# A change to a kernel

A Trainium2 kernel in raw Bass for eight cores. Each change is traced through the code before it is run; then its result is given, and at the end why.

## The inputs

The reference program's inputs, by name, type and shape, before any split over the cores:

~~~text
L0_attn_hidden_states: float32 [8, 2048, 2048]
L0_attn_Wq: float32 [2048, 2048]
L0_attn_Wk: float32 [2048, 2048]
L0_attn_Wv: float32 [2048, 2048]
L0_attn_Wb: float32 [2048, 2048]
L0_attn_Wo: float32 [2048, 2048]
L0_ffn_W_g: float32 [8192, 2048]
L0_ffn_W_u: float32 [8192, 2048]
L0_ffn_W_d: float32 [2048, 8192]
~~~

## The kernel

This version passes the check below. Parts that the changes do not touch are left out, as marked.

~~~python
import contextlib
import numpy as np
import concourse.bass as bass
import concourse.mybir as mybir
from concourse.bass_utils import run_bass_kernel_spmd
F32 = mybir.dt.float32
F16 = mybir.dt.float16
BF16 = mybir.dt.bfloat16
F8 = mybir.dt.float8e4
AF = mybir.ActivationFunctionType
ALU = mybir.AluOpType
AX = mybir.AxisListType
S = 2048
D = 2048
FH = 8192
LN_EPS = 1e-5
RMS_EPS = 1e-8
MAGIC = 12582912.0
PSCALE = 2.0 ** -18
STEPS = 32
BLOCKS = [b // 2 + 8 * (b % 2) for b in range(16)]
GROUPS = [(0, 0, 0), (0, 1, 0), (0, 0, 1), (0, 1, 1)]
GROUPS += [(hp, m, nt) for hp in range(1, 32) for m in (0, 1) for nt in (0, 1)]
LAST_GROUP = {2 * hp + m: g for g, (hp, m, nt) in enumerate(GROUPS)}
SIGNS = {0: [(1, q) for q in range(4)], 3: [(2, q) for q in range(4)]}
SIGNS.update({g: [(g // 2 + 1, 2 * (g % 2)), (g // 2 + 1, 2 * (g % 2) + 1)] for g in range(4, 126)})
QORDER = (2, 3, 0, 1)
SLOTS = {4 + 7 * k + i // 2: [(2 * k + (i + j) // 4, (i + j) % 4) for j in (0, 1)]
         for k in range(16) for i in (0, 2, 4, 6)}
OUTER_P = (0, 1, 5, 4, 6, 2, 3)
OUTER_W = (0, 2, 5, 4, 3, 1, 6)
OUTER_ADD = ((), ("u1",), ("u1",), ("u2",), ("v",), ("v", "u2"), ("u3",))
OUTER_TO = (("u1",), ("h11",), ("u2",), ("v",), (), ("h22", "u3"), ())
OUTER_END = {1: (0, 0), 4: (0, 1), 5: (1, 1), 6: (1, 0)}
ROWS = (4, 6)
INNER = (("a11", 0, False), ("a12", 4, False), ("s2", 0, True), ("a21", 0, True), ("s1", 4, False),
         ("a12", 0, False), ("a22", 4, False))
W_ORDER = (0, 4, 1, 2, 3)
TILES = ((0, 0), (1, 1), (0, 1), (1, 0))
RING = 12
def result_table():
    out, n_slot, n_x, stored, count = [], 0, 0, {}, [0] * 16
    loaded, user = [0] * 8, [None] * 8
    for o in range(7):
        for k in range(16):
            nt, dn = TILES[k // 4]
            i = 16 * o + k
            r = dict(o=o, k=k, nt=nt, dn=dn, j=k % 4, slots=[], adds=[], x=None, free=[])
            for _ in range(max(1, len(OUTER_TO[o]))):
                if o in ROWS and k >= 12:
                    slot = k
                else:
                    slot = n_slot % RING
                    n_slot += 1
                r["slots"].append(slot)
                r["free"].append(count[slot])
            for m, name in enumerate(OUTER_ADD[o]):
                u = (2 * k + m) % 8 if len(OUTER_ADD[o]) == 2 else k % 4
                loaded[u] += 1
                left = count[8 + u] if u >= 4 else 0
                r["adds"].append(dict(u=u, nth=loaded[u], user=user[u], left=left, name=name,
                                      stored=stored[name, nt, dn, k % 4]))
                user[u] = i
            if o in OUTER_END:
                r["x"] = n_x
                n_x += 1
            for name, slot in zip(OUTER_TO[o], r["slots"]):
                count[slot] += 1
                stored[name, nt, dn, k % 4] = (slot, count[slot])
            if o in ROWS:
                count[r["slots"][0]] += 1
            r["y"] = list(count)
            out.append(r)
    return out, stored
RESULTS, STORED = result_table()
def build():
    nc = bass.Bass("TRN2", target_bir_lowering=False)
    def dram(name, shape, dt, kind="Internal"):
        return nc.dram_tensor(name, shape, dt, kind=kind).ap()
    x_h = dram("x", [S, D], F32, "ExternalInput")
    xt_h = dram("xt", [4, 128, 16, 512], F32, "ExternalInput")
    wa_h = dram("wa", [8, 128, 16384], F32, "ExternalInput")
    wo_h = dram("wo", [128, 16, 2048], F32, "ExternalInput")
    wgu_h = dram("wgu", [64, 4, 128, 1024], F32, "ExternalInput")
    wd_h = dram("wd", [32, 4, 128, 1024], F32, "ExternalInput")
    cst_h = dram("cst", [128, 512], F32, "ExternalInput")
    y_h = dram("y", [S, D], F32, "ExternalOutput")
    so = dram("so", [16, 128, 16, 128], BF16)
    x1d = dram("x1d", [S, D], F32)
    pod = dram("pod", [7, 2, 128, 32, 512], F16)
    tbd = dram("tbd", [7, 7, 128, 16, 512], F8)
    acc = {n: dram(n, [2, 4, 128, 1024], F32) for n in ("u1", "u2", "u3", "v", "h11", "h22")}
    with contextlib.ExitStack() as stack:
        def sem(name):
            return stack.enter_context(nc.semaphore(name))
        def psum(name):
            return stack.enter_context(nc.psum_tensor(name, [128, 512], F32))
        def place(parts):
            out = {}
            with contextlib.ExitStack() as phase:
                for name, shape, dt in parts:
                    out[name] = phase.enter_context(nc.sbuf_tensor(name, shape, dt))
            return out
        pb = [psum(f"pb{i}") for i in range(8)]
        identf = stack.enter_context(nc.sbuf_tensor("identf", [128, 128], F32))
        onesf = stack.enter_context(nc.sbuf_tensor("onesf", [128, 128], F32))
        ident16 = stack.enter_context(nc.sbuf_tensor("ident16", [128, 128], F16))
        identb = stack.enter_context(nc.sbuf_tensor("identb", [128, 128], BF16))
        dq = stack.enter_context(nc.sbuf_tensor("dq", [128, 16], F32))
        cons = stack.enter_context(nc.sbuf_tensor("cons", [128, 4], F32))
        sm = stack.enter_context(nc.sbuf_tensor("sm", [128, 2, 40], F32))
        diag = stack.enter_context(nc.sbuf_tensor("diag", [128, 128], F32))
        mask = stack.enter_context(nc.sbuf_tensor("mask", [128, 256], F32))
        mv = stack.enter_context(nc.sbuf_tensor("mv", [128, 16, 2], F32))
        fin = stack.enter_context(nc.sbuf_tensor("fin", [128, 3, 16], F32))
        dsc = stack.enter_context(nc.sbuf_tensor("dsc", [128, 16], F32))
        eps_ln, eps_rms, magic = cons[:, 0:1], cons[:, 1:2], cons[:, 2:3]
        A = place([(f"x_fm{t}", [128, 16, 512], BF16) for t in range(4)]
                  + [(f"wset{i}", [128, 16384], BF16) for i in range(2)]
                  + [("qk", [128, 2, 2, 2, 512], BF16), ("k_tok", [128, 2, 4, 256], BF16),
                     ("u_tok", [128, 2, 4, 256], BF16), ("sig", [128, 2, 256], F32), ("att", [128, 2, 256], BF16),
                     ("state", [128, 2, 256], BF16), ("o_sb", [128, 2, 4, 256], BF16), ("wds", [128, 3, 1024], F32),
                     ("tb", [128, 4, 7, 1024], F8), ("ts", [128, 3, 7, 512], F8)])
        x_fm = [A[f"x_fm{t}"] for t in range(4)]
        wset = [A[f"wset{i}"] for i in range(2)]
        qk, k_tok, u_tok, sig, att = A["qk"], A["k_tok"], A["u_tok"], A["sig"], A["att"]
        state, o_sb, wds, tb, ts = A["state"], A["o_sb"], A["wds"], A["tb"], A["ts"]
        F = place([("_f0", [128, 16, 512], BF16), ("wqs", [128, 4096], F32), ("xs", [128, 16, 512], F32),
# ... lines 129 to 131 left out
        B = place([("wo_hi", [128, 8, 2048], BF16), ("xo0", [128, 4, 8, 512], F16), ("wo_lo", [128, 8, 2048], BF16),
# ... lines 133 to 139 left out
        C = place([("xt0", [128, 4, 8, 512], F16), ("_xo0", [128, 4, 8, 512], F16), ("xt1", [128, 2, 8, 512], F16),
# ... lines 141 to 145 left out
        def xop(nt, k):
            if k < 4:
                return xo[nt][:, k, :, :]
            if nt == 0:
                return C["xt0"][:, k - 4, :, :]
            return C["xt0"][:, 3, :, :] if k == 4 else C["xt1"][:, k - 5, :, :]
        E = place([("pa0", [128, 16, 512], F16), ("wb0", [128, 16, 512], F8), ("wb1", [128, 16, 512], F8),
# ... lines 153 to 160 left out
        L = place([("hrow", [128, 4, 1024], F32), ("_l1", [128, 2, 16, 512], F8), ("_l2", [128, 3, 16, 512], F16),
# ... lines 162 to 217 left out
        a_sum = sem("a_sum")
        pm = sem("pm")
        rc = sem("rc")
        cv = sem("cv")
        gm = sem("gm")
        sl = sem("sl")
        pv = sem("pv")
        p_out = [sem(f"p_out{i}") for i in range(2)]
        pa_in = [sem(f"pa_in{i}") for i in range(6)]
        wb_in = [sem(f"wb_in{i}") for i in range(5)]
        p31_in = [sem(f"p31_in{i}") for i in range(2)]
        s_sum = sem("s_sum")
        iv_mm = sem("iv_mm")
# ... lines 231 to 245 left out
        PLACE = []
        pl = dict(a11=0, a12=1, a21=2, a22=3, s1=4, s2=5)
        for _ in range(7):
            PLACE.append(pl)
            pl = dict(a11=pl["a11"], a12=pl["s2"], a21=pl["a21"], a22=pl["s1"], s1=pl["a12"], s2=pl["a22"])
        def p_place(o, name):
            return pa[PLACE[o][name]]
        def p_loaded(e, o, name):
            k = PLACE[o][name]
            n = sum(PLACE[i][a] == k for i in range(o + 1) for a in ("a11", "a12", "a21", "a22"))
            e.wait_ge(pa_in[k], 16 * n)
        def blk_of(r):
            return OUTER_END[r["o"]][0] * 8 + r["nt"] * 4 + r["j"]
        def result_place(slot):
            return ct[:, slot, :] if slot < RING else uld[:, slot - 8, :]
        def row_tiles(o, i):
            return [r for r in RESULTS[16 * o:16 * o + 16] if (r["nt"], r["j"]) == (i // 4, i % 4)]
        X_USE = [i for i, r in enumerate(RESULTS) if r["x"] is not None]
        def sync_program(e):
            e.dma_start(mask[:, :], cst_h[:, 0:256]).then_inc(cst_in, 16)
            e.dma_start(identf[:, :], cst_h[:, 256:384]).then_inc(cst_in, 16)
            for i in range(4):
                e.dma_start(xs[:, 4 * i:4 * i + 4, :], xt_h[0, :, 4 * i:4 * i + 4, :]).then_inc(xs_in[i], 16)
                e.dma_start(wqs[:, 1024 * i:1024 * (i + 1)], wa_h[0, :, 1024 * i:1024 * (i + 1)]).then_inc(wqs_in[i], 16)
            for i in range(2):
                e.dma_start(ks[:, 2048 * i:2048 * (i + 1)], wa_h[0, :, 4096 + 2048 * i:4096 + 2048 * (i + 1)]
                            ).then_inc(ks_in[i], 16)
            for i in range(4):
                e.dma_start(vbs[:, 2048 * i:2048 * (i + 1)], wa_h[0, :, 8192 + 2048 * i:8192 + 2048 * (i + 1)]
                            ).then_inc(vbs_in[i], 16)
            for i in range(4):
                e.wait_ge(x_cast, i + 1)
                e.dma_start(xs[:, 4 * i:4 * i + 4, :], xt_h[1, :, 4 * i:4 * i + 4, :]).then_inc(xs_in[i], 16)
            def load_wds(i):
                if i >= 128:
                    return
                if i >= 3:
                    e.wait_ge(wd_sgn, i - 2)
                e.dma_start(wds[:, i % 3, :], wd_h[i // 4, i % 4, :, :]).then_inc(wds_in[i % 3], 16)
            def store_so(s):
                hg, t = s // 4, s % 4
                e.wait_ge(o_ev, 4 * (s + 1))
                dst = so[t * 4:(t + 1) * 4, :, hg * 2:(hg + 1) * 2, :].transpose([1, 0, 2, 3]).rearrange(
                    "p c h j -> p c (h j)")
                e.dma_start(dst, o_sb[:, s % 2, :, :]).then_inc(so_out[s % 2], 16)
            def store_pair(k):
                e.wait_ge(wd_sum, 12 * (k + 1))
                i, j = (2 * k) % 4, (2 * k + 1) % 4
                for n, src, done in ((4, ts[:, 0, :, :], ts_out), (2, ts[:, 1, :, :], ts_out), (6, ts[:, 2, :, :], ts_out),
                                     (0, tb[:, i, :, 0:512], tb_out[i]), (3, tb[:, i, :, 512:1024], tb_out[i]),
                                     (1, tb[:, j, :, 0:512], tb_out[j]), (5, tb[:, j, :, 512:1024], tb_out[j])):
                    e.dma_start(tbd[:, n, :, k, :].transpose([1, 0, 2]), src).then_inc(done, 16)
            def load_ob(b):
                t = BLOCKS[b]
                if b == 0:
                    for i in range(4):
                        e.wait_ge(tb_out[i], 32 * 8)
                    e.wait_ge(ts_out, 48 * 16)
                if b >= 2:
                    e.wait_ge(wo_mm, 4 * (b - 1))
                s = 28 + t // 4
                e.wait_ge(so_out[s % 2], 16 * (s // 2 + 1))
                e.dma_start(ob[b % 2][:, :, :], so[t, :, :, :]).then_inc(ob_in[b % 2], 16)
            def load_xh(b):
                t = BLOCKS[b]
                if b >= 3:
                    e.wait_ge(x1_out[b % 3], 16 * (b // 3))
                    e.wait_ge(qf_made, b - 2)
                e.dma_start(xh[b % 3][:, :], x_h[t * 128:(t + 1) * 128, :]).then_inc(xh_in[b % 3], 16)
            def load_stg(i):
                u, q = i // 4, QORDER[i % 4]
                if i >= 2:
                    e.wait_ge(sgn, i - 1)
                e.dma_start(stg[:, i % 2, :], wgu_h[u, q, :, :]).then_inc(stg_in[i % 2], 16)
            n_in = 3
            for s in range(STEPS):
                if s == 0:
                    e.wait_ge(w_cast, 6)
                    for i in range(3):
                        load_wds(i)
                for slot in range(4):
                    q = 4 * s + slot
                    if slot == 3 and s > 0:
                        store_so(s - 1)
                    if q >= 13 and (q - 13) % 7 == 0 and (q - 13) // 7 < 16:
                        store_pair((q - 13) // 7)
                    for _ in SLOTS.get(q, ()):
                        load_wds(n_in)
                        n_in += 1
            load_ob(0)
            for b in range(3):
                load_xh(b)
            load_ob(1)
            store_so(31)
            e.wait_ge(so_out[1], 256)
            load_stg(0)
            load_stg(1)
            for b in range(16):
                if b + 2 < 16:
                    load_ob(b + 2)
                e.wait_ge(x1_made, b + 1)
                t = BLOCKS[b]
                e.dma_start(x1d[t * 128:(t + 1) * 128, :], xh[b % 3][:, :]).then_inc(x1_out[b % 3], 16)
                if b in (6, 7):
                    load_stg(b - 4)
                if b in (8, 9):
                    load_stg(b - 4)
                if b >= 1 and b + 2 < 16:
                    load_xh(b + 2)
            def store_p(n):
                e.wait_ge(pv, 4 * (n + 1))
                dst = pod[:, n % 2, :, n // 2, :].transpose([1, 0, 2])
                e.dma_start(dst, pp[:, n % 2, :, :]).then_inc(p_out[n % 2], 16)
            n_stg = 6
            for g in range(128):
                if g > 0 and GROUPS[g - 1][1] == 1 and g < 127:
                    store_p(2 * GROUPS[g - 1][0] + GROUPS[g - 1][2])
                for _ in SIGNS.get(g, ()):
                    if n_stg < 256:
                        load_stg(n_stg)
                        n_stg += 1
            def load_p(o, name, lo=0, hi=16):
                nt, kh = int(name[1]) - 1, int(name[2]) - 1
                k = PLACE[o][name]
                e.dma_start(pa[k][:, lo:hi, :], pod[OUTER_P[o], nt, :, kh * 16 + lo:kh * 16 + hi, :]
                            ).then_inc(pa_in[k], 16)
            def load_w(n):
                if n >= 49:
                    return
                k = W_ORDER[n % 5]
                e.dma_start(wb[k][:, :, :], tbd[OUTER_W[n // 7], n % 7, :, :, :]).then_inc(wb_in[k], 16)
            def load_tile(i):
                r = RESULTS[i]
                cols = slice(r["dn"] * 512, (r["dn"] + 1) * 512)
                for a in r["adds"]:
                    slot, count = a["stored"]
                    if a["user"] is not None:
                        e.wait_ge(f_made, a["user"] + 1)
                    if a["left"] > 0:
                        e.wait_ge(ct_out[8 + a["u"]], 16 * a["left"])
                    e.wait_ge(ct_out[slot], 16 * count)
                    e.dma_start(uld[:, a["u"], :], acc[a["name"]][r["nt"], r["j"], :, cols]
                                ).then_inc(uld_in[a["u"]], 16)
                if r["x"] is not None:
                    n = r["x"]
                    dh = OUTER_END[r["o"]][1]
                    row = blk_of(r) * 128
                    if n >= 4:
                        e.wait_ge(f_made, X_USE[n - 4] + 1)
                    e.dma_start(xld[:, n % 4, :], x1d[row:row + 128, dh * 1024 + r["dn"] * 512:
                                                      dh * 1024 + (r["dn"] + 1) * 512]).then_inc(xld_in[n % 4], 16)
            n_load = 0
            def load_to(end):
                nonlocal n_load
                while n_load < min(112, end):
                    load_tile(n_load)
                    n_load += 1
            def store_tile(i):
                r = RESULTS[i]
                cols = slice(r["dn"] * 512, (r["dn"] + 1) * 512)
                e.wait_ge(f_made, i + 1)
                for slot, name in zip(r["slots"], OUTER_TO[r["o"]]):
                    e.dma_start(acc[name][r["nt"], r["j"], :, cols], ct[:, slot, :]).then_inc(ct_out[slot], 16)
                load_to(82 if 78 <= i < 80 else i + 5)
            def store_y(o, i):
                th, dh = OUTER_END[o]
                row = slice(th * 1024 + i * 128, th * 1024 + (i + 1) * 128)
                e.wait_ge(y_made, (0 if o == 4 else 8) + i + 1)
                for r in row_tiles(o, i):
                    lo = dh * 1024 + r["dn"] * 512
                    slot = r["slots"][0]
                    e.dma_start(y_h[row, lo:lo + 512], result_place(slot)).then_inc(ct_out[slot], 16)
            e.wait_ge(gm, 128)
            load_w(1)
            e.wait_ge(pm, 7 * 127)
            for i in (0, 1):
                e.wait_ge(p_out[i], 16 * 31)
            load_p(0, "a11")
            load_w(0)
            load_p(0, "a12", 0, 15)
            load_p(0, "a21")
            store_p(62)
            e.wait_ge(pm, 7 * 128)
            load_p(0, "a22", 0, 15)
            for n in (2, 3, 4):
                load_w(n)
            e.wait_ge(p31_in[1], 16)
            for o in range(6):
                for k in range(7):
                    e.wait_ge(iv_mm, 28 * o + 4 * k + 4)
                    load_w(7 * o + k + 5)
                    if k == 0:
                        e.wait_ge(s_sum, 4 * o + 3)
                        load_p(o + 1, "a11")
                        if o == 5:
                            for i in range(4, 8):
                                store_y(4, i)
                            load_to(84)
                    elif k == 1:
                        for i in range(4):
                            store_tile(16 * o + i)
                    elif k == 2:
                        e.wait_ge(s_sum, 4 * o + 4)
                        load_p(o + 1, "a12")
                    elif k == 3:
                        load_p(o + 1, "a21")
                    elif k == 4:
                        load_p(o + 1, "a22")
                        for i in range(4, 8):
                            store_tile(16 * o + i)
                    else:
                        for i in range(4 * k - 12, 4 * k - 8):
                            store_tile(16 * o + i)
                        if o == 4 and k == 6:
                            for i in range(4):
                                store_y(4, i)
            e.wait_ge(iv_mm, 28 * 6 + 4)
            load_w(47)
            for k in range(4):
                store_tile(96 + k)
            e.wait_ge(iv_mm, 28 * 6 + 8)
            load_w(48)
            for k in range(4, 8):
                store_tile(96 + k)
            for i in range(4):
                store_tile(96 + 8 + i)
                store_y(6, i)
            for i in range(4):
                store_y(6, 4 + i)
            for i in range(2):
                e.wait_ge(hr_out[i], 64)
            e.wait_ge(hl_out, 128)
            for i in range(16):
                e.wait_ge(ct_out[i], 16 * RESULTS[-1]["y"][i])
        def scalar_program(e):
            n_st = 0
            def wd_sign(unit, q):
                n = 4 * unit + q
                e.wait_ge(wds_in[n % 3], 16 * (n // 3 + 1))
                if unit >= 4:
                    e.wait_ge(tb_out[unit % 4], 32 * (unit // 4))
                e.activation(tb[:, unit % 4, q, :], wds[:, n % 3, :], AF.Sign, saturate=False).then_inc(wd_sgn, 1)
            def copy_state(s, c):
                nonlocal n_st
                if s < 0 or (s % 4) * 4 + c == 15:
                    return
                e.wait_ge(st_mm, n_st + 1)
                e.activation(state[:, n_st % 2, :], pb[7][:, 0:256], AF.Copy).then_inc(st_ev, 1)
                n_st += 1
            for i in range(4):
                cols = slice(1024 * i, 1024 * (i + 1))
                e.wait_ge(wqs_in[i], 16)
                e.activation(wset[0][:, cols], wqs[:, cols], AF.Copy).then_inc(w_cast, 1)
            for i in range(2):
                e.wait_ge(ks_in[i], 16)
                e.activation(wset[0][:, 4096 + 2048 * i:4096 + 2048 * (i + 1)], ks[:, 2048 * i:2048 * (i + 1)], AF.Copy
                             ).then_inc(w_cast, 1)
            e.wait_ge(ready, 1)
            for s in range(STEPS):
                def signs(slot):
                    for unit, q in SLOTS.get(4 * s + slot, ()):
                        wd_sign(unit, q)
                def k_copy(h):
                    e.wait_ge(pa_mm, 8 * s + 3 + h)
                    e.activation(qk[:, s % 2, 1, h, :], pb[(2 + h) % 4][:, :], AF.Copy).then_inc(k_ev, 1)
                def sigmoid(j):
                    e.wait_ge(pa_mm, 8 * s + 5 + j)
                    if s * 4 + j >= 2:
                        e.wait_ge(u_ev, s * 4 + j - 1)
                    e.activation(sig[:, j % 2, :], pb[j][:, 256:512], AF.Sigmoid).then_inc(sig_ev, 1)
                copy_state(s - 1, 0)
                signs(0)
                k_copy(0)
                copy_state(s - 1, 1)
                signs(1)
                k_copy(1)
                copy_state(s - 1, 2)
                signs(2)
                sigmoid(0)
                copy_state(s - 1, 3)
                sigmoid(1)
                signs(3)
                e.wait_ge(kt_mm, s + 1)
                e.activation(k_tok[:, s % 2, :, :].rearrange("p a b -> p (a b)"), pb[4][:, :].bitcast(BF16), AF.Copy
                             ).then_inc(kt_ev, 1)
                sigmoid(2)
                sigmoid(3)
            def evict_tr(b, banks):
                t = BLOCKS[b]
                th, nt, jj = t // 8, t % 8 // 4, t % 4
                for kh in range(2):
                    e.wait_ge(tr_mm, 2 * b + kh + 1)
                    e.activation(xo[nt][:, kh * 2 + th, :, jj * 128:(jj + 1) * 128],
                                 pb[banks[kh]][:, :].bitcast(F16).rearrange("p (k j) -> p k j", k=8), AF.Copy
                                 ).then_inc(tr_ev, 1)
                e.wait_ge(db_mm, b + 1)
                e.activation(d_bc[:, th, nt, jj * 128:(jj + 1) * 128], pb[banks[2]][:, 0:128], AF.Copy
                             ).then_inc(db_ev, 1)
            def make_qf(b):
                e.wait_ge(q_scale, b + 1)
                if b > 0:
                    e.wait_ge(xq_made, b)
                e.activation(qf[:, :], xh[b % 3][:, :], AF.Identity, bias=magic, scale=sm[:, b % 2, 35:36]
                             ).then_inc(qf_made, 1)
            def normalize(b):
                m = sm[:, b % 2, :]
                e.wait_ge(ln_var, b + 1)
                e.activation(m[:, 29:30], m[:, 25:26], AF.Sqrt, bias=eps_ln).then_inc(ln_sd, 1)
                e.wait_ge(ln_inv, b + 1)
                e.activation(m[:, 31:32], m[:, 30:31], AF.Sqrt, bias=eps_rms).then_inc(rv_sd, 1)
                e.activation(xh[b % 3][:, :], xh[b % 3][:, :], AF.Identity, bias=m[:, 28:29], scale=m[:, 27:28]
                             ).then_inc(x1_made, 1)
            def sign_weights(u, i):
                n = 4 * u + i
                e.wait_ge(stg_in[n % 2], 16 * (n // 2 + 1))
                if u == 1:
                    e.wait_ge(wo_mm, 64)
                if u >= 2:
                    e.wait_ge(pm, 7 * (LAST_GROUP[u - 2] + 1))
                e.activation(ao[u % 2][:, QORDER[i], :], stg[:, n % 2, :], AF.Sign).then_inc(sgn, 1)
            for b in range(16):
                if b == 0:
                    copy_state(31, 0)
                    copy_state(31, 1)
                    copy_state(31, 2)
                if b >= 2:
                    evict_tr(b - 2, (4, 5, 6))
                if b >= 1:
                    make_qf(b - 1)
                if b == 5:
                    e.wait_ge(so_out[0], 256)
                    sign_weights(0, 0)
                    sign_weights(0, 1)
                if b == 9:
                    sign_weights(0, 2)
                    sign_weights(0, 3)
                normalize(b)
            n_gate = 0
            def copy_r(g, i):
                m = GROUPS[g][1]
                n = 3 * g + i
                e.wait_ge(pm, 7 * g + (1, 3, 5)[i])
                if n >= 4:
                    e.wait_ge(cv, 5 * ((n - 4) // 3) + (1, 2, 4)[(n - 4) % 3])
                e.activation(rr[:, n % 4, :], pb[4 * (g % 2)][:, :], AF.Copy, scale=PSCALE if m else 1.0
                             ).then_inc(rc, 1)
            def silu_pair(g, th):
                nonlocal n_gate
                hp, m, nt = GROUPS[g]
                e.wait_ge(gm, 2 * n_gate + th + 1)
                if hp > 0:
                    e.wait_ge(pv, 4 * (2 * (hp - 1) + nt + 1))
                e.activation(ss[:, nt, th, :, :], cc[:, th, :, :], AF.Silu).then_inc(sl, 1)
                if th == 1:
                    n_gate += 1
            for g in range(128):
                todo = list(SIGNS.get(g, ()))
                copy_r(g, 0)
                if g > 0 and GROUPS[g - 1][1] == 0:
                    if g == 1:
                        e.wait_ge(x1_out[2], 80)
                    silu_pair(g - 1, 0)
                    silu_pair(g - 1, 1)
                copy_r(g, 1)
                if g == 0:
                    evict_tr(14, (4, 5, 6))
                half = (len(todo) + 1) // 2
                for u, i in todo[:half]:
                    sign_weights(u, i)
                if g == 0:
                    make_qf(15)
                if g == 1:
                    evict_tr(15, (0, 1, 2))
                copy_r(g, 2)
                for u, i in todo[half:]:
                    sign_weights(u, i)
            def deviation(first, last, step):
                e.wait_ge(st_var, step)
                e.activation(fin[:, 0, first:last], mv[:, first:last, 1], AF.Sqrt, bias=eps_ln).then_inc(st_sd, 1)
            def block_y(o, i, step):
                n = OUTER_END[o][0] * 8 + i
                e.wait_ge(st_inv, step)
                for r in row_tiles(o, i):
                    t = result_place(r["slots"][0])
                    y = e.activation(t, t, AF.Identity, bias=fin[:, 2, n:n + 1], scale=fin[:, 1, n:n + 1])
                y.then_inc(y_made, 1)
            e.wait_ge(pv, 256)
            e.dma_start(pod[:, 1, :, 31, :].transpose([1, 0, 2]), pp[:, 1, :, :]).then_inc(p_out[1], 16)
            for i in (0, 1):
                e.wait_ge(p_out[i], 16 * 32)
            for nt, name in enumerate(("a12", "a22")):
                e.dma_start(p_place(0, name)[:, 15, :], pod[0, nt, :, 31, :]).then_inc(p31_in[nt], 16)
            for o in range(7):
                for j in range(4):
                    e.wait_ge(iv_mm, 28 * o + j + 1)
                    if o > 0:
                        e.wait_ge(c_ev, 20 * (o - 1) + 16 + j + 1)
                    e.activation(r13[:, j, :], pb[j][:, :], AF.Copy).then_inc(r_ev, 1)
                for j in range(4):
                    e.wait_ge(iv_mm, 28 * o + 8 + j + 1)
                    if o > 0:
                        e.wait_ge(c_ev, 20 * (o - 1) + 12 + j + 1)
                    e.activation(r2[:, j, :], pb[j][:, :], AF.Copy).then_inc(r_ev, 1)
                for j in range(4):
                    e.wait_ge(iv_mm, 28 * o + 12 + j + 1)
                    e.wait_ge(c_ev, 20 * o + j + 1)
                    e.activation(r13[:, j, :], pb[j][:, :], AF.Copy).then_inc(r_ev, 1)
                if o == 4:
                    for h in range(2):
                        deviation(4 * h, 4 * h + 4, h + 1)
                        for i in range(4 * h, 4 * h + 4):
                            block_y(4, i, h + 1)
            for i in range(8):
                deviation(8 + i, 9 + i, 3 + i)
                if i > 0:
                    block_y(6, i - 1, 2 + i)
            block_y(6, 7, 10)
        def tensor_program(e):
            n_st = 0
            def scan_a(s, c):
                if s < 0:
                    return
                n = 4 * s + c
                if c == 0:
                    e.wait_ge(q_ev, 2 * (s + 1))
                    e.wait_ge(k_ev, 2 * (s + 1))
                if n >= 1:
                    e.wait_ge(masked, n)
                for h in range(2):
                    cols = slice(c * 128, (c + 1) * 128)
                    lo = (n % 2) * 256 + h * 128
                    mm = e.matmul(pb[5][:, lo:lo + 128], qk[:, s % 2, 1, h, cols], qk[:, s % 2, 0, h, cols],
                                  start=True, stop=True, skip_group_check=True)
                mm.then_inc(a_mm, 1)
            def scan_b(s, c):
                nonlocal n_st
                if s < 0:
                    return
                n = 4 * s + c
                g = (s % 4) * 4 + c
                if c == 0:
                    e.wait_ge(u_ev, 4 * (s + 1))
                    e.wait_ge(kt_ev, s + 1)
                e.wait_ge(masked, n + 1)
                if n >= 1:
                    e.wait_ge(o_ev, n)
                if n_st > 0:
                    e.wait_ge(st_ev, n_st)
                for h in range(2):
                    lo = (n % 2) * 256 + h * 128
                    u_l = u_tok[:, s % 2, c, h * 128:(h + 1) * 128]
                    mm = e.matmul(pb[6][:, lo:lo + 128], u_l, att[:, n % 2, h * 128:(h + 1) * 128],
                                  start=True, stop=g == 0, skip_group_check=True)
                    if g > 0:
                        mm = e.matmul(pb[6][:, lo:lo + 128], state[:, (n_st - 1) % 2, h * 128:(h + 1) * 128],
                                      qk[:, s % 2, 0, h, c * 128:(c + 1) * 128],
                                      start=False, stop=True, skip_group_check=True)
                mm.then_inc(o_mm, 1)
                if g < 15:
                    for h in range(2):
                        mm = e.matmul(pb[7][:, h * 128:(h + 1) * 128], k_tok[:, s % 2, c, h * 128:(h + 1) * 128],
                                      u_tok[:, s % 2, c, h * 128:(h + 1) * 128], start=g == 0 and h == 0,
                                      stop=g == 14 and h == 1, skip_group_check=True)
                    mm.then_inc(st_mm, 1)
                    n_st += 1
            e.wait_ge(ready, 1)
            for s in range(STEPS):
                hg, t = s // 4, s % 4
                w = wset[hg % 2]
                def project(i):
                    if i < 4:
                        if s > 0:
                            e.wait_ge(u_ev, 4 * (s - 1) + i + 1)
                    elif i < 6:
                        e.wait_ge(q_ev, 2 * s + i - 3)
                    else:
                        e.wait_ge(k_ev, 2 * s + i - 5)
                    if t == 0 and hg > 0 and i == 0:
                        e.wait_ge(q_in[hg % 2], 64 * (hg // 2 + hg % 2))
                    if t == 0 and hg > 0 and i == 2:
                        e.wait_ge(k_in[hg % 2], 64 * (hg // 2 + hg % 2))
                    if t == 0 and hg > 0 and i == 4:
                        e.wait_ge(vb_in[hg % 2], 128 * (hg // 2 + hg % 2))
                    if hg == 0 and t > 1 and i == 0:
                        e.wait_ge(x_in[t], 16)
                    for kt in range(16):
                        if s == 0 and i == 0 and kt % 4 == 0:
                            e.wait_ge(x_cast, kt // 4 + 1)
                            e.wait_ge(w_cast, kt // 4 + 1)
                        if s == 0 and i == 2 and kt % 8 == 0:
                            e.wait_ge(w_cast, 5 + kt // 8)
                        if s == 0 and i == 4 and kt % 4 == 0:
# ... lines 738 to 814 left out
            products = ((0, 0, 0, True), (1, 1, 2, True), (0, 5, 5, False), (2, 4, 4, True), (0, 2, 1, False),
                        (3, 3, 6, True), (1, 6, 3, True))
            for g, (hp, m, nt) in enumerate(GROUPS):
                u = 2 * hp + m
                first = hp == 0 and m == 0
                for k, (bank, wk, xk, start) in enumerate(products):
                    if k == 0:
                        if g == 0:
# ... lines 823 to 855 left out
                    for kt in range(8):
                        mm = e.matmul(pb[4 * (g % 2) + bank][:, :], ao[u % 2][:, wk, kt * 128:(kt + 1) * 128],
                                      x[:, kt, :], start=start and kt == 0, stop=kt == 7, skip_group_check=True)
                    mm.then_inc(pm, 1)
                    if g == 0 and k == 2:
                        turn(14, (4, 5, 6))
# ... lines 862 to 865 left out
            for o in range(7):
                for n, (name, bank, more) in enumerate(INNER):
                    k = W_ORDER[(7 * o + n) % 5]
                    pblk, wblk = p_place(o, name), wb[k]
                    e.wait_ge(wb_in[k], 16 * ((7 * o + n) // 5 + 1))
                    if n == 0:
                        p_loaded(e, o, "a11")
                    elif n == 1:
                        p_loaded(e, o, "a12")
                        if o == 0:
                            e.wait_ge(p31_in[0], 16)
                    elif n == 2:
                        e.wait_ge(s_sum, 4 * o + 2)
# ... lines 879 to 908 left out
        def vector_program(e):
# ... lines 910 to 916 left out
            def scan_mask(s, c):
                if s < 0:
                    return
                n = 4 * s + c
                lo = (n % 2) * 256
                e.wait_ge(a_mm, n + 1)
                e.tensor_tensor(att[:, n % 2, :], pb[5][:, lo:lo + 256], mask[:, :], op=ALU.mult).then_inc(masked, 1)
            def scan_out(s, c):
                if s < 0:
                    return
                n = 4 * s + c
                lo = (n % 2) * 256
                e.wait_ge(o_mm, n + 1)
                if c == 0 and s >= 2:
                    e.wait_ge(so_out[s % 2], 16 * (s // 2))
                e.tensor_copy(o_sb[:, s % 2, c, :], pb[6][:, lo:lo + 256]).then_inc(o_ev, 1)
            def cast_x(t, i):
                e.wait_ge(xs_in[i], 16 * (t + 1))
                if t == 1:
                    e.wait_ge(w_cast, 4)
                e.tensor_copy(x_fm[t][:, 4 * i:4 * i + 4, :], xs[:, 4 * i:4 * i + 4, :]).then_inc(x_cast, 1)
# ... lines 938 to 940 left out
                def q_copy(h):
                    e.wait_ge(pa_mm, 8 * s + 1 + h)
                    e.tensor_copy(qk[:, s % 2, 0, h, :], pb[h][:, :]).then_inc(q_ev, 1)
                def gate_v(j):
                    e.wait_ge(sig_ev, 4 * s + j + 1)
                    e.tensor_tensor(u_tok[:, s % 2, j, :], pb[j][:, 0:256], sig[:, j % 2, :], op=ALU.mult
                                    ).then_inc(u_ev, 1)
# ... lines 948 to 969 left out
            def add_x(b, i):
                m = sm[:, b % 2, :]
                cols = slice(i * 512, (i + 1) * 512)
                e.wait_ge(wo_mm, 4 * b + i + 1)
                e.tensor_tensor(xh[b % 3][:, cols], xh[b % 3][:, cols], pb[i][:, :], op=ALU.add).then_inc(wo_add, 1)
                e.drain()
                e.bn_stats(m[:, i * 6:(i + 1) * 6], xh[b % 3][:, cols])
            def stats(b):
                m = sm[:, b % 2, :]
                e.drain()
                e.bn_aggr(m[:, 24:26], m[:, 0:24]).then_inc(ln_var, 1)
                e.wait_ge(ln_sd, b + 1)
                e.reciprocal(m[:, 27:28], m[:, 29:30])
                e.drain()
                e.scalar_tensor_tensor(m[:, 28:29], m[:, 24:25], -1.0, m[:, 27:28], op0=ALU.mult, op1=ALU.mult)
                e.scalar_tensor_tensor(m[:, 30:31], m[:, 25:26], m[:, 27:28], m[:, 27:28], op0=ALU.mult,
                                       op1=ALU.mult).then_inc(ln_inv, 1)
            def scales(b):
                m = sm[:, b % 2, :]
                e.wait_ge(x1_made, b + 1)
                e.wait_ge(rv_sd, b + 1)
                e.tensor_reduce(m[:, 33:34], xh[b % 3][:, :], axis=AX.X, op=ALU.max, apply_absolute_value=True)
                e.reciprocal(m[:, 32:33], m[:, 31:32])
                e.drain()
                e.reciprocal(m[:, 34:35], m[:, 33:34])
                e.tensor_scalar(dq[:, BLOCKS[b]:BLOCKS[b] + 1], m[:, 33:34], 1.0 / 127.0, m[:, 32:33], op0=ALU.mult,
                                op1=ALU.mult)
                e.drain()
                e.tensor_scalar_mul(m[:, 35:36], m[:, 34:35], 127.0).then_inc(q_scale, 1)
            def quantize(b):
                e.wait_ge(qf_made, b + 1)
                if b > 0:
                    e.wait_ge(tr_mm, 2 * b)
                    e.wait_ge(db_mm, b)
                e.tensor_scalar(diag[:, :], identf[:, :], dq[:, BLOCKS[b]:BLOCKS[b] + 1], None, op0=ALU.mult)
                e.tensor_scalar(xq[:, :], qf[:, :], MAGIC, None, op0=ALU.subtract).then_inc(xq_made, 1)
# ... lines 1006 to 1020 left out
            def t_sum(nt, k, a, b, dst, op):
                e.tensor_tensor(xop(nt, dst)[:, 0:5, :], xop(nt, a)[:, 0:5, :], xop(nt, b)[:, 0:5, :], op=op
                                ).then_inc(t_dve, 1)
                e.drain()
# ... lines 1025 to 1032 left out
            for g, (hp, m, nt) in enumerate(GROUPS):
                X, Y, V, Z = (pb[4 * (g % 2) + i] for i in range(4))
                sc = PSCALE if m else 1.0
                def r(i):
                    return rr[:, (3 * g + i) % 4, :]
                e.wait_ge(pm, 7 * g + 2)
                e.wait_ge(rc, 3 * g + 1)
                if n_gate > 0:
# ... lines 1041 to 1044 left out
                if g == 0:
                    quantize(15)
                e.wait_ge(pm, 7 * g + 4)
                e.wait_ge(rc, 3 * g + 2)
                e.scalar_tensor_tensor(cc[:, 1, 0, :], V[:, :], sc, r(1), op0=ALU.mult, op1=ALU.add).then_inc(cv, 1)
                e.wait_ge(rc, 3 * g + 3)
                e.scalar_tensor_tensor(cc[:, 1, 1, :], V[:, :], sc, r(2), op0=ALU.mult, op1=ALU.add).then_inc(cv, 1)
                if g == 1:
# ... lines 1053 to 1056 left out
                    t_sum(1, 3, 5, 2, 6, ALU.subtract)
                e.wait_ge(pm, 7 * g + 6)
                e.scalar_tensor_tensor(cc[:, 0, 1, :], Z[:, :], -sc, r(2), op0=ALU.mult, op1=ALU.add).then_inc(cv, 1)
                e.wait_ge(pm, 7 * g + 7)
                e.drain()
                e.scalar_tensor_tensor(cc[:, 1, 0, :], Y[:, :], sc, cc[:, 1, 0, :], op0=ALU.mult, op1=ALU.add
# ... lines 1063 to 1071 left out
                else:
                    p = pp[:, n_up % 2, :, :]
                    if n_up >= 2:
                        e.wait_ge(p_out[n_up % 2], 16 * (n_up // 2))
                    if n_up == 0:
                        e.wait_ge(x1_out[0], 96)
# ... lines 1078 to 1087 left out
            def p_sum(o, dst, a, b, op):
                e.tensor_tensor(p_place(o, dst)[:, :, :], p_place(o, a)[:, :, :], p_place(o, b)[:, :, :], op=op
                                ).then_inc(s_sum, 1)
                e.drain()
            def s1(o):
                p_loaded(e, o, "a21")
                p_loaded(e, o, "a22")
                if o == 0:
                    e.tensor_tensor(p_place(0, "s1")[:, 0:15, :], p_place(0, "a21")[:, 0:15, :],
                                    p_place(0, "a22")[:, 0:15, :], op=ALU.add)
                    e.wait_ge(p31_in[1], 16)
                    e.tensor_tensor(p_place(0, "s1")[:, 15, :], p_place(0, "a21")[:, 15, :],
                                    p_place(0, "a22")[:, 15, :], op=ALU.add).then_inc(s_sum, 1)
                    e.drain()
                else:
                    e.wait_ge(iv_mm, 28 * (o - 1) + 24)
                    p_sum(o, "s1", "a21", "a22", ALU.add)
            def s2(o):
                p_loaded(e, o, "a11")
                if o > 0:
                    e.wait_ge(iv_mm, 28 * o)
                p_sum(o, "s2", "s1", "a11", ALU.subtract)
            def s3(o):
                p_sum(o, "a21", "a11", "a21", ALU.subtract)
            def s4(o):
                e.wait_ge(iv_mm, 28 * o + 8)
                p_sum(o, "a12", "a12", "s2", ALU.subtract)
            def result(i):
                r = RESULTS[i]
# ... lines 1117 to 1160 left out
            def aggregate(first, last):
                e.drain()
                for n in range(first, last):
                    mm = e.bn_aggr(mv[:, n, :], bst[:, n, :])
                mm.then_inc(st_var, 1)
            def scale_rows(first, last, step):
                e.wait_ge(st_sd, step)
                e.reciprocal(fin[:, 1, first:last], fin[:, 0, first:last])
                e.drain()
                e.scalar_tensor_tensor(fin[:, 2, first:last], mv[:, first:last, 0], -1.0, fin[:, 1, first:last],
                                       op0=ALU.mult, op1=ALU.mult).then_inc(st_inv, 1)
            e.tensor_scalar_mul(dsc[:, :], dq[:, :], 2.0 ** 18)
            e.wait_ge(pm, 7 * 128)
            s1(0)
            s2(0)
            for i in (0, 1):
                e.wait_ge(p_out[i], 16 * 32)
            for o in range(7):
                s3(o)
# ... lines 1180 to 1206 left out
            def load_piece(n):
                hg, i = 1 + n // 16, n % 16
                done = (q_in, k_in, vb_in, vb_in)[i // 4][hg % 2]
                if hg >= 2:
                    e.wait_ge(pa_mm, 32 * (hg - 1))
                e.dma_start(wset[hg % 2][:, 1024 * i:1024 * (i + 1)], wa_h[hg, :, 1024 * i:1024 * (i + 1)]
                            ).then_inc(done, 16)
            n_piece = 0
            def next_piece(q):
                nonlocal n_piece
                if n_piece < 112 and q >= 16 * (n_piece // 16):
                    load_piece(n_piece)
                    n_piece += 1
            def load_x(t):
                e.dma_start(x_fm[t][:, :, :], xt_h[t, :, :, :]).then_inc(x_in[t], 16)
# ... lines 1222 to 1278 left out
            def unit_sums(u):
                a = ao[u % 2]
                e.wait_ge(sgn, 4 * u + 2)
                e.tensor_tensor(a[:, 4, :], a[:, 2, :], a[:, 3, :], op=ALU.add).then_inc(a_sum, 1)
                e.wait_ge(sgn, 4 * u + 3)
                e.wait_ge(a_sum, 4 * u + 1)
                e.tensor_tensor(a[:, 5, :], a[:, 4, :], a[:, 0, :], op=ALU.subtract).then_inc(a_sum, 1)
                e.tensor_tensor(a[:, 2, :], a[:, 0, :], a[:, 2, :], op=ALU.subtract).then_inc(a_sum, 1)
                e.wait_ge(sgn, 4 * u + 4)
                e.wait_ge(a_sum, 4 * u + 2)
                e.tensor_tensor(a[:, 6, :], a[:, 1, :], a[:, 5, :], op=ALU.subtract).then_inc(a_sum, 1)
            def t_sums(nt):
                def half(k):
                    return xop(nt, k)[:, 5:8, :]
                e.tensor_tensor(half(4), half(1), half(0), op=ALU.subtract).then_inc(t_pool, 1)
                e.wait_ge(t_pool, 4 * nt + 1)
                e.tensor_tensor(half(5), half(3), half(4), op=ALU.subtract).then_inc(t_pool, 1)
                e.tensor_tensor(half(1), half(3), half(1), op=ALU.subtract).then_inc(t_pool, 1)
                e.wait_ge(t_pool, 4 * nt + 2)
                e.tensor_tensor(half(6), half(5), half(2), op=ALU.subtract).then_inc(t_pool, 1)
# ... lines 1299 to 1307 left out
            def load_h11(k):
                if k >= 2:
                    e.wait_ge(hr_out[k % 2], 32)
                e.dma_start(hrow[:, 2 * (k % 2):2 * (k % 2) + 2, :],
                            acc["h11"][k // 2, 2 * (k % 2):2 * (k % 2) + 2, :, :].transpose([1, 0, 2])
                            ).then_inc(hr_in[k % 2], 16)
            def norm_h11(k):
                e.wait_ge(hr_in[k % 2], 16 * (k // 2 + 1))
                for i in (2 * k, 2 * k + 1):
                    row = hrow[:, i % 4, :]
                    e.tensor_scalar(row, row, fin[:, 1, i:i + 1], fin[:, 2, i:i + 1], op0=ALU.mult, op1=ALU.add
                                    ).then_inc(half_made, 1)
                    e.wait_ge(half_made, i + 1)
                    e.dma_start(y_h[i * 128:(i + 1) * 128, 0:1024], row).then_inc(hr_out[k % 2], 16)
            def load_h22(k):
                e.dma_start(hl[:, 2 * k:2 * k + 2, :],
                            acc["h22"][k // 2, 2 * (k % 2):2 * (k % 2) + 2, :, :].transpose([1, 0, 2])
                            ).then_inc(hl_in[k], 16)
            def norm_h22(i):
                n = 8 + i
                e.wait_ge(hl_in[i // 2], 16)
                e.wait_ge(st_inv, 3 + i)
                e.tensor_scalar(hl[:, i, :], hl[:, i, :], fin[:, 1, n:n + 1], fin[:, 2, n:n + 1],
                                op0=ALU.mult, op1=ALU.add).then_inc(half_made, 1)
                e.wait_ge(half_made, 8 + i + 1)
                e.dma_start(y_h[n * 128:(n + 1) * 128, 1024:2048], hl[:, i, :]).then_inc(hl_out, 16)
# ... lines 1334 to 1359 left out
            def _(e):
                sync_program(e)
            @block.scalar
            def _(e):
                scalar_program(e)
            @block.tensor
            def _(e):
                tensor_program(e)
            @block.vector
            def _(e):
                vector_program(e)
            @block.gpsimd
            def _(e):
                gpsimd_program(e)
    return nc
def kernel(L0_attn_hidden_states, L0_attn_Wq, L0_attn_Wk, L0_attn_Wv,
# ... lines 1376 to 1379 left out
    def heads(w):
        return w.reshape(16, 128, 8, 256).transpose(2, 1, 0, 3)
    wa = np.concatenate([heads(wq).reshape(8, 128, 4096), heads(wk).reshape(8, 128, 4096),
                         np.concatenate([heads(wv), heads(wb)], axis=3).reshape(8, 128, 8192)], axis=2)
    def quarters(w):
        t = np.asarray(w, dtype=np.float32).reshape(2, 32, 128, 2, 8, 128)
        return t.transpose(1, 0, 3, 5, 4, 2).reshape(32, 4, 128, 1024)
# ... lines 1387 to 1390 left out
    cst[:, 0:256] = np.tile(np.triu(np.ones((128, 128), dtype=np.float32)), (1, 2))
# ... lines 1392 to 1396 left out
    for b in range(8):
        m = {"x": np.ascontiguousarray(x[b]),
             "xt": np.ascontiguousarray(x[b].reshape(4, 512, 16, 128).transpose(0, 3, 2, 1))}
        m.update(shared)
        in_maps.append(m)
    res = run_bass_kernel_spmd(nc, in_maps, core_ids=list(range(8)))
    return np.stack([r["y"] for r in res.results], axis=0)
~~~

## The check

Each version is built for the chip and then run in the instruction-level simulator with its race detector on. The run must end, and the outputs must be finite and agree with the reference within bounds. A version can fail by a data race, a semaphore race, a deadlock, NaN or inf, wrong values, a read of memory that it has not written, or a refusal by the build. The simulator fills memory that was never written with NaN and refuses most reads of bytes that still belong to an earlier tile. The race detector takes semaphore waits and drains, with what follows from them, as order. Queue order serves between TensorE's matmuls and transposes, except in the row-tile case below; on another engine it does not order a compute instruction's write after an earlier compute instruction's read, whatever the distance. It also counts as data races, when nothing orders them, two engines on one PSUM bank and 32-partition quadrant, reads included; two matmuls from different row tiles of one tiling mode into one bank and quadrant; and two Pool instructions in which different Q7 cores both read or both write the same 16 partitions, the cores being counted from each operand's start partition. A wait on an engine's compute instruction covers its earlier compute instructions. Most reads of SBUF or PSUM bytes last written under another tensor's name are refused, padding included.

## Change 1, to the kernel above

~~~diff
--- before.py
+++ after.py
@@ -20,10 +20,12 @@
 STEPS = 32
 BLOCKS = [b // 2 + 8 * (b % 2) for b in range(16)]
 GROUPS = [(0, 0, 0), (0, 1, 0), (0, 0, 1), (0, 1, 1)]
-GROUPS += [(hp, m, nt) for hp in range(1, 32) for m in (0, 1) for nt in (0, 1)]
+GROUPS += [(hp, m, nt) for hp in range(1, 31) for m in (0, 1) for nt in (0, 1)]
+GROUPS += [(31, 0, 0), (31, 1, 0), (31, 0, 1), (31, 1, 1)]
 LAST_GROUP = {2 * hp + m: g for g, (hp, m, nt) in enumerate(GROUPS)}
 SIGNS = {0: [(1, q) for q in range(4)], 3: [(2, q) for q in range(4)]}
-SIGNS.update({g: [(g // 2 + 1, 2 * (g % 2)), (g // 2 + 1, 2 * (g % 2) + 1)] for g in range(4, 126)})
+SIGNS.update({g: [(g // 2 + 1, 2 * (g % 2)), (g // 2 + 1, 2 * (g % 2) + 1)] for g in range(4, 124)})
+SIGNS[124] = [(63, q) for q in range(4)]
 QORDER = (2, 3, 0, 1)
 SLOTS = {4 + 7 * k + i // 2: [(2 * k + (i + j) // 4, (i + j) % 4) for j in (0, 1)]
          for k in range(16) for i in (0, 2, 4, 6)}
@@ -356,14 +358,6 @@
                 e.wait_ge(pv, 4 * (n + 1))
                 dst = pod[:, n % 2, :, n // 2, :].transpose([1, 0, 2])
                 e.dma_start(dst, pp[:, n % 2, :, :]).then_inc(p_out[n % 2], 16)
-            n_stg = 6
-            for g in range(128):
-                if g > 0 and GROUPS[g - 1][1] == 1 and g < 127:
-                    store_p(2 * GROUPS[g - 1][0] + GROUPS[g - 1][2])
-                for _ in SIGNS.get(g, ()):
-                    if n_stg < 256:
-                        load_stg(n_stg)
-                        n_stg += 1
             def load_p(o, name, lo=0, hi=16):
                 nt, kh = int(name[1]) - 1, int(name[2]) - 1
                 k = PLACE[o][name]
@@ -374,6 +368,20 @@
                     return
                 k = W_ORDER[n % 5]
                 e.dma_start(wb[k][:, :, :], tbd[OUTER_W[n // 7], n % 7, :, :, :]).then_inc(wb_in[k], 16)
+            n_stg = 6
+            for g in range(128):
+                if g == 126:
+                    e.wait_ge(pm, 7 * 126)
+                    e.wait_ge(p_out[0], 16 * 31)
+                    load_p(0, "a11")
+                    load_w(0)
+                    load_p(0, "a12", 0, 15)
+                if g > 0 and GROUPS[g - 1][1] == 1:
+                    store_p(2 * GROUPS[g - 1][0] + GROUPS[g - 1][2])
+                for _ in SIGNS.get(g, ()):
+                    if n_stg < 256:
+                        load_stg(n_stg)
+                        n_stg += 1
             def load_tile(i):
                 r = RESULTS[i]
                 cols = slice(r["dn"] * 512, (r["dn"] + 1) * 512)
@@ -415,20 +423,17 @@
                     lo = dh * 1024 + r["dn"] * 512
                     slot = r["slots"][0]
                     e.dma_start(y_h[row, lo:lo + 512], result_place(slot)).then_inc(ct_out[slot], 16)
+            e.wait_ge(p_out[1], 16 * 31)
+            load_p(0, "a21")
+            e.wait_ge(p_out[0], 16 * 32)
+            e.dma_start(p_place(0, "a12")[:, 15, :], pod[0, 0, :, 31, :]).then_inc(p31_in[0], 16)
             e.wait_ge(gm, 128)
             load_w(1)
-            e.wait_ge(pm, 7 * 127)
-            for i in (0, 1):
-                e.wait_ge(p_out[i], 16 * 31)
-            load_p(0, "a11")
-            load_w(0)
-            load_p(0, "a12", 0, 15)
-            load_p(0, "a21")
-            store_p(62)
             e.wait_ge(pm, 7 * 128)
             load_p(0, "a22", 0, 15)
             for n in (2, 3, 4):
                 load_w(n)
+            e.wait_ge(p31_in[0], 16)
             e.wait_ge(p31_in[1], 16)
             for o in range(6):
                 for k in range(7):
@@ -631,10 +636,8 @@
                 y.then_inc(y_made, 1)
             e.wait_ge(pv, 256)
             e.dma_start(pod[:, 1, :, 31, :].transpose([1, 0, 2]), pp[:, 1, :, :]).then_inc(p_out[1], 16)
-            for i in (0, 1):
-                e.wait_ge(p_out[i], 16 * 32)
-            for nt, name in enumerate(("a12", "a22")):
-                e.dma_start(p_place(0, name)[:, 15, :], pod[0, nt, :, 31, :]).then_inc(p31_in[nt], 16)
+            e.wait_ge(p_out[1], 16 * 32)
+            e.dma_start(p_place(0, "a22")[:, 15, :], pod[0, 1, :, 31, :]).then_inc(p31_in[1], 16)
             for o in range(7):
                 for j in range(4):
                     e.wait_ge(iv_mm, 28 * o + j + 1)
~~~

### Trace

Step 1, the hunks.
(a) `GROUPS` reorders only hp=31: g=124..127 become (31,0,0), (31,1,0), (31,0,1), (31,1,1). `SIGNS` stops its pairs at g=123 and gives g=124 all four quarters of unit 63.
(b) The sync loop over g moves below `load_p` and `load_w`, gains a g==126 prologue (`pm`, `p_out[0]`, pa[0], wb[0], pa[1] rows 0 to 14), and drops `g < 127`.
(c) After the loop: a wait on `p_out[1]`, the a21 load (pa[2]), a wait on `p_out[0]` at 512, the a12 row 15 store with `p31_in[0]`, and a new sync wait on `p31_in[0]`.
(d) Scalar keeps only `p_out[1]` and the a22 row 15.

Step 2, unit numbers. `LAST_GROUP[62]` becomes 126 (it was 125), `LAST_GROUP[63]` stays 127, and `LAST_GROUP[61]` is (30,1,1), g=4+4*29+3=123. Does signing unit 63 at g=124 overwrite ao[1] too early? `e.wait_ge(pm, 7 * (LAST_GROUP[u - 2] + 1))` is pm>=868, so groups through 123 are finished. Unit 62 stays in ao[0]; no unit 64 exists to overwrite it before g=126. Both units remain valid to the end.

Step 3, staging loads. Before g=124, `n_stg` is 6+4+4+2*120=254. At g=124 sync issues 254 and 255, then the limit 256 stops it. `load_stg(254)` needs sgn>=253, which is the sign of n=252, unit 63's first quarter. Its data was load 252, issued at g=123 and needing sgn>=251, reached by n=250 at scalar g=123. Load 255 needs n=253, the second sign. Scalar's third sign, n=254, waits for `stg_in[0]` at 16*128, given by load 254. The chain advances without a cycle.

Step 4, does tensor at g=125 find unit 63? Scalar signs two quarters after `copy_r(124, 1)` and two after `copy_r(124, 2)`; these need only pm of group 124 and cv of earlier parts. `unit_sums(63)` needs sgn 254, 255, 256. The weight waits of tensor's loop over `products` are partly left out, but hp=0 uses the same interleaving, (0,0,0), (0,1,0), (0,0,1), (0,1,1), with the same index u. Nothing printed makes tensor's progress a condition for those signs beyond group 124.

Step 5, gate and up counts. The gates are still nt=0 then nt=1, so `n_gate` is 62 at g=124 and 63 at g=126. `silu_pair(124)` runs at scalar g=125 and waits pv>=4*61=244, which is n_up=60, g=122. `silu_pair(126)` runs at g=127 and waits pv>=248, n_up=61, g=123. The ups are n_up=62 at g=125 and 63 at g=127, giving pv 252 and 256. Each up follows the silu of its own gate. At g=127 scalar's first copy waits for pm 890 and for `cv` of group 125, both reachable before the last silu. No wait points forward in time.

Step 6, stores of p. g=123 gives `store_p(60)` and g=124 gives `store_p(61)`. At g=125 and g=127 the preceding group is a gate, so none is issued. g=126 gives `store_p(62)`, since GROUPS[125] is (31,1,0); it waits pv>=252. Store 63 stays with scalar. So `p_out[0]` gets 32 stores and `p_out[1]` 32, each once. The g==126 wait for 16*31 is met by stores 0,2,..,60, all issued by g=123. The vector wait before n_up=63 is `p_out[1]`>=16*31, met by store 61. No deadlock.

Step 7, early loads against x. `xt0` and pa0 both start their phases. xt0 holds four 8192-byte pieces; pa0 is 16384 bytes and covers xop(0,4) and xop(0,5), wb0 is 8192 and covers xop(0,6), wb1 covers xop(1,4). `load_w(0)` goes to wb[0]; `load_w(1)` goes to wb[4] because `W_ORDER[1]` is 4. The last nt=0 group is now g=125, and the prologue waits `pm, 7 * 126`, so pa0 and wb0 overwrite finished operands. wb1 is nt=1 and still waits pm 896.

Step 8, pa[1] and pa[2]. Their offsets are in left-out lines. They previously waited pm 889, the end of the last nt=0 group; the new pm 882 is the end of the last nt=0 group in the new order. If either lay over ao[0], still read at g=126, this would be a race; no printed line places it there, and xo0 follows xt0 in `C`. Open only by omission.

Step 9, DRAM side. a11 reads pod rows 0..15 of nt=0 and a12 rows 16..30; `p_out[0]` at 496 covers hp 0..30. a21 reads nt=1 rows 0..15 under `p_out[1]` at 496. Row 31 of nt=0 is read after `p_out[0]` at 512. The Trainium skill's DMA page states that only the full completion count orders a dependent DMA, and each of these waits is that full count. Store 62 touches row 31 only, apart from the early reads. tbd was finished at `load_ob(0)`, which waited all `tb_out` and `ts_out`.

Step 10, users of pa[1] row 15. Tensor waits `p31_in[0]` at n==1 of o==0. Vector's `s4` writes a12 after iv_mm>=8, hence after that tensor wait. Each `p31_in` still has one increment of 16.

Step 11, the removed scalar wait on `p_out[0]` at 512. Does scalar later write bytes that store 62 still reads, pp[:,0]? The first r13 writes wait only iv_mm 1..4, and product n=0 needs a11 and wb0, neither of which implies store 62 landed. From n=1 on, tensor waits `p31_in[0]`, issued after `p_out[0]` reached 512, so the r2 writes are covered. Vector keeps its own wait on both `p_out` before `s3`. pa[3] row 15 is the neighbour of rows 0..14, which were already loaded without that wait. Whether r13 lies over pp is left out; this is the remaining exposure.

Step 12, `gm` at 128 now means the end of gate g=126, later than before and also the end of unit 62. Whatever wb[4] covers is protected at least to the last gate and the last use of ao[0]. PSUM waits between g=126 and the first inner product are in left-out lines; the copies count by `rc`, three per group, and Vector's `scalar_tensor_tensor` results by `cv`, five per group of either kind.

Step 13, weighing. No printed line shows a fault. The riskiest new access is the early load of pa[0], wb[0] and pa[1], closed by `e.wait_ge(pm, 7 * 126)` with the nt=0 groups ending at g=125. The lesser doubt is r13 against pp after the lost wait. The forecast is a pass, with a data race as the alternative.

Verdict before the run: it passes the check (chance of passing: 68 in 100).

### Result

The version passed the check.

## Why change 1 passed

A near version failed with a data race:

~~~text
RaceCondition: Single-core race (core 0)
WRITE(wb1) without proper synchronization with prior op READ(xt0) which is PE instruction #13777, but this WRITE is only synchronized with PE instructions through #13752. The current op is SDMA packets on HWDGE queue of SP (qSPDynamicHW) engines 0,1,2,3,4,5,6,7,8,9,10,11,12,13,14,15 (#665 on engine 0).
Prior Instruction I-22379 :  PE Matmult out=[dt.float32@pb6_set:[[512, 128], [1, 512]]] in=[dt.float16@xt0_set+12288:[[16384, 128], [1, 512]], dt.bfloat16@ao1_set+4096:[[7168, 128], [1, 128]]] start_tensor_calc=True stop_tensor_calc=False tile_size=(128, 128) tile_position=(0, 0) 
[cut]
~~~

From that version to this one:

~~~diff
--- before.py
+++ after.py
@@ -430,8 +430,7 @@
             e.wait_ge(gm, 128)
             load_w(1)
-            load_w(2)
             e.wait_ge(pm, 7 * 128)
             load_p(0, "a22", 0, 15)
-            for n in (3, 4):
+            for n in (2, 3, 4):
                 load_w(n)
             e.wait_ge(p31_in[0], 16)
~~~

The narrowest place is the `wb1` load. With `W_ORDER = (0, 4, 1, 2, 3)`, `load_w(2)` writes `wb[1]`. The message shows that those bytes belong to `xt0`, and `xop` puts (1,4) in the fourth piece of `xt0`. Group 127 is (31, 1, 1), so its product `(2, 4, 4, True)` still reads that piece. Here `load_w(2)` stands after `e.wait_ge(pm, 7 * 128)`, the end of all 128 groups.

The near version issued it after `e.wait_ge(gm, 128)` only. Its message names that product: `pb6` is bank 4+2 of an odd group, `ao1` offset 4096 is index 4, `xt0` offset 12288 is piece 3. Tensor was ordered through #13752 and the read is #13777. The 25 steps are three products of eight matmuls plus the first of the fourth, so `gm` reached only the end of group 126.

The deciding rule is the check's: a wait on an engine's compute instruction covers that instruction and its earlier compute instructions, none later. The early `pa[0]` and `wb[0]` loads hold by the same rule: `pm` at 882 ends group 125, now the last with nt=0.

On a chip. No chip run of this version is shown, and a pass in the simulator leaves that open.

The trace in hindsight. The forecast was right. Step 1 misnames one transfer: the a12 row 15 DMA under `p31_in[0]` is a load from `pod` into `pa[1]`, not a store, as steps 9 and 10 treat it. Step 7 decided it: it maps `wb1` to xop(1,4) and keeps that load behind pm 896, which is exactly what the near version lost. Step 12's reading of `gm` as the end of group 126 agrees with #13752. Steps 4, 8, 11 and 12 rested partly on left-out lines. The pass settles for the simulator the doubts on `pa[1]` and `pa[2]` over weights, and on `r13` against `pp` after the removed `p_out[0]` wait; which line or placement closes them is not printed.

To carry over. When loads into reused SBUF are moved ahead of the end of a phase, find for each the last product that reads the old bytes, and check that the semaphore waited on counts past that product, not merely past another group kind's last one.
